# Tensor-engine warm-up before the first tile's transposes, paced by the embedding gathers

A Trainium2 kernel in raw Bass, reviewed for correctness before it was run.

## The reference

~~~python
import numpy as np
import jax
import jax.numpy as jnp
def _softmax(x, axis=-1):
    return jax.nn.softmax(x, axis=axis)
def _gelu(x):
    return jax.nn.gelu(x, approximate=True)
def _silu(x):
    return jax.nn.silu(x)
def _sigmoid(x):
    return jax.nn.sigmoid(x)
def _layernorm(x, axis=-1, eps=1e-05):
    m = jnp.mean(x, axis=axis, keepdims=True)
    v = jnp.var(x, axis=axis, keepdims=True)
    return (x - m) / jnp.sqrt(v + eps)
def _scatter_add(tgt, idx, src, axis=0):
    return tgt.at[idx].add(src)
def _segment_sum(src, seg, n):
    return jax.ops.segment_sum(src, seg, n)
kernel_name = 'mk_dlrm_tower_d1_rec_r8_5aebca'
def setup_inputs(seed: int=0):
    np.random.seed(seed)
    _w = jnp.asarray
    def _rec_inputs():
        import jax
        import jax.numpy as jnp
        _tk = jax.random.key(seed)
        dense_ctx = jax.random.normal(jax.random.fold_in(_tk, 190), (2048, 16), jnp.float32)
        ids = jnp.stack([jax.random.randint(jax.random.fold_in(_tk, 200 + f), (2048,), 0, v, jnp.int32) for f, v in enumerate([1250, 1250, 125000, 125000, 12500, 125000, 125000, 125000, 1250, 12500, 12500, 12500, 12500, 12500, 1000, 1000, 125000, 12500, 1000, 1000, 1250, 12500, 1250, 12500, 12500, 1250, 125000, 125000, 1250, 1250, 12500, 12500, 12500, 125000, 125000, 1250, 125000, 1250, 1250])], axis=1)
        tbl_0 = 0.05 * jax.random.normal(jax.random.fold_in(_tk, 500 + 0), (1250, 16), jnp.float32)
        tbl_1 = 0.05 * jax.random.normal(jax.random.fold_in(_tk, 500 + 1), (1250, 16), jnp.float32)
        tbl_2 = 0.05 * jax.random.normal(jax.random.fold_in(_tk, 500 + 2), (125000, 16), jnp.float32)
        tbl_3 = 0.05 * jax.random.normal(jax.random.fold_in(_tk, 500 + 3), (125000, 16), jnp.float32)
        tbl_4 = 0.05 * jax.random.normal(jax.random.fold_in(_tk, 500 + 4), (12500, 16), jnp.float32)
        tbl_5 = 0.05 * jax.random.normal(jax.random.fold_in(_tk, 500 + 5), (125000, 16), jnp.float32)
        tbl_6 = 0.05 * jax.random.normal(jax.random.fold_in(_tk, 500 + 6), (125000, 16), jnp.float32)
        tbl_7 = 0.05 * jax.random.normal(jax.random.fold_in(_tk, 500 + 7), (125000, 16), jnp.float32)
        tbl_8 = 0.05 * jax.random.normal(jax.random.fold_in(_tk, 500 + 8), (1250, 16), jnp.float32)
        tbl_9 = 0.05 * jax.random.normal(jax.random.fold_in(_tk, 500 + 9), (12500, 16), jnp.float32)
        tbl_10 = 0.05 * jax.random.normal(jax.random.fold_in(_tk, 500 + 10), (12500, 16), jnp.float32)
        tbl_11 = 0.05 * jax.random.normal(jax.random.fold_in(_tk, 500 + 11), (12500, 16), jnp.float32)
        tbl_12 = 0.05 * jax.random.normal(jax.random.fold_in(_tk, 500 + 12), (12500, 16), jnp.float32)
        tbl_13 = 0.05 * jax.random.normal(jax.random.fold_in(_tk, 500 + 13), (12500, 16), jnp.float32)
        tbl_14 = 0.05 * jax.random.normal(jax.random.fold_in(_tk, 500 + 14), (1000, 16), jnp.float32)
        tbl_15 = 0.05 * jax.random.normal(jax.random.fold_in(_tk, 500 + 15), (1000, 16), jnp.float32)
        tbl_16 = 0.05 * jax.random.normal(jax.random.fold_in(_tk, 500 + 16), (125000, 16), jnp.float32)
        tbl_17 = 0.05 * jax.random.normal(jax.random.fold_in(_tk, 500 + 17), (12500, 16), jnp.float32)
        tbl_18 = 0.05 * jax.random.normal(jax.random.fold_in(_tk, 500 + 18), (1000, 16), jnp.float32)
        tbl_19 = 0.05 * jax.random.normal(jax.random.fold_in(_tk, 500 + 19), (1000, 16), jnp.float32)
        tbl_20 = 0.05 * jax.random.normal(jax.random.fold_in(_tk, 500 + 20), (1250, 16), jnp.float32)
        tbl_21 = 0.05 * jax.random.normal(jax.random.fold_in(_tk, 500 + 21), (12500, 16), jnp.float32)
        tbl_22 = 0.05 * jax.random.normal(jax.random.fold_in(_tk, 500 + 22), (1250, 16), jnp.float32)
        tbl_23 = 0.05 * jax.random.normal(jax.random.fold_in(_tk, 500 + 23), (12500, 16), jnp.float32)
        tbl_24 = 0.05 * jax.random.normal(jax.random.fold_in(_tk, 500 + 24), (12500, 16), jnp.float32)
        tbl_25 = 0.05 * jax.random.normal(jax.random.fold_in(_tk, 500 + 25), (1250, 16), jnp.float32)
        tbl_26 = 0.05 * jax.random.normal(jax.random.fold_in(_tk, 500 + 26), (125000, 16), jnp.float32)
        tbl_27 = 0.05 * jax.random.normal(jax.random.fold_in(_tk, 500 + 27), (125000, 16), jnp.float32)
        tbl_28 = 0.05 * jax.random.normal(jax.random.fold_in(_tk, 500 + 28), (1250, 16), jnp.float32)
        tbl_29 = 0.05 * jax.random.normal(jax.random.fold_in(_tk, 500 + 29), (1250, 16), jnp.float32)
        tbl_30 = 0.05 * jax.random.normal(jax.random.fold_in(_tk, 500 + 30), (12500, 16), jnp.float32)
        tbl_31 = 0.05 * jax.random.normal(jax.random.fold_in(_tk, 500 + 31), (12500, 16), jnp.float32)
        tbl_32 = 0.05 * jax.random.normal(jax.random.fold_in(_tk, 500 + 32), (12500, 16), jnp.float32)
        tbl_33 = 0.05 * jax.random.normal(jax.random.fold_in(_tk, 500 + 33), (125000, 16), jnp.float32)
        tbl_34 = 0.05 * jax.random.normal(jax.random.fold_in(_tk, 500 + 34), (125000, 16), jnp.float32)
        tbl_35 = 0.05 * jax.random.normal(jax.random.fold_in(_tk, 500 + 35), (1250, 16), jnp.float32)
        tbl_36 = 0.05 * jax.random.normal(jax.random.fold_in(_tk, 500 + 36), (125000, 16), jnp.float32)
        tbl_37 = 0.05 * jax.random.normal(jax.random.fold_in(_tk, 500 + 37), (1250, 16), jnp.float32)
        tbl_38 = 0.05 * jax.random.normal(jax.random.fold_in(_tk, 500 + 38), (1250, 16), jnp.float32)
        _rk = jax.random.fold_in(_tk, 7)
        W_top1 = 0.0606339 * jax.random.normal(jax.random.fold_in(_tk, 801), (272, 512), jnp.float32)
        W_top2 = 0.0441942 * jax.random.normal(jax.random.fold_in(_tk, 802), (512, 256), jnp.float32)
        W_top3 = 0.0625 * jax.random.normal(jax.random.fold_in(_tk, 803), (256, 1), jnp.float32)
        b_top1 = jnp.zeros((512,), jnp.float32)
        b_top2 = jnp.zeros((256,), jnp.float32)
        return (dense_ctx, ids, tbl_0, tbl_1, tbl_2, tbl_3, tbl_4, tbl_5, tbl_6, tbl_7, tbl_8, tbl_9, tbl_10, tbl_11, tbl_12, tbl_13, tbl_14, tbl_15, tbl_16, tbl_17, tbl_18, tbl_19, tbl_20, tbl_21, tbl_22, tbl_23, tbl_24, tbl_25, tbl_26, tbl_27, tbl_28, tbl_29, tbl_30, tbl_31, tbl_32, tbl_33, tbl_34, tbl_35, tbl_36, tbl_37, tbl_38, W_top1, b_top1, W_top2, b_top2, W_top3)
    dense_ctx, ids, tbl_0, tbl_1, tbl_2, tbl_3, tbl_4, tbl_5, tbl_6, tbl_7, tbl_8, tbl_9, tbl_10, tbl_11, tbl_12, tbl_13, tbl_14, tbl_15, tbl_16, tbl_17, tbl_18, tbl_19, tbl_20, tbl_21, tbl_22, tbl_23, tbl_24, tbl_25, tbl_26, tbl_27, tbl_28, tbl_29, tbl_30, tbl_31, tbl_32, tbl_33, tbl_34, tbl_35, tbl_36, tbl_37, tbl_38, W_top1, b_top1, W_top2, b_top2, W_top3 = _rec_inputs()
    def _L0_rec_setup():
        import jax, jax.numpy as jnp
        import numpy as np
        B, F0, D = (256, 39, 16)
        LAYER_SIZES = [128, 128, 128]
        key = jax.random.key(seed)
        ks = jax.random.split(key, 1 + 2 * len(LAYER_SIZES))
        inputs = jax.random.normal(ks[0], (B, F0, D), dtype=jnp.float32)
        out = {'inputs': inputs}
        field_nums = [F0]
        for i, size in enumerate(LAYER_SIZES):
            fk = field_nums[-1]
            fan_in = F0 * fk
            scale = np.sqrt(2.0 / (fan_in + size)).astype(np.float32)
            out[f'w{i}'] = jax.random.normal(ks[1 + 2 * i], (F0, fk, size), dtype=jnp.float32) * scale
            out[f'b{i}'] = jnp.zeros((size,), dtype=jnp.float32)
            field_nums.append(size // 2)
        return out
    _L0_rec_all = _L0_rec_setup()
    _L0_rec_in = {k: v for k, v in _L0_rec_all.items() if k in ('w0', 'w1', 'w2', 'b0', 'b1', 'b2')}
    del _L0_rec_all
    return {'dense_ctx': dense_ctx, 'ids': ids, 'tbl_0': tbl_0, 'tbl_1': tbl_1, 'tbl_2': tbl_2, 'tbl_3': tbl_3, 'tbl_4': tbl_4, 'tbl_5': tbl_5, 'tbl_6': tbl_6, 'tbl_7': tbl_7, 'tbl_8': tbl_8, 'tbl_9': tbl_9, 'tbl_10': tbl_10, 'tbl_11': tbl_11, 'tbl_12': tbl_12, 'tbl_13': tbl_13, 'tbl_14': tbl_14, 'tbl_15': tbl_15, 'tbl_16': tbl_16, 'tbl_17': tbl_17, 'tbl_18': tbl_18, 'tbl_19': tbl_19, 'tbl_20': tbl_20, 'tbl_21': tbl_21, 'tbl_22': tbl_22, 'tbl_23': tbl_23, 'tbl_24': tbl_24, 'tbl_25': tbl_25, 'tbl_26': tbl_26, 'tbl_27': tbl_27, 'tbl_28': tbl_28, 'tbl_29': tbl_29, 'tbl_30': tbl_30, 'tbl_31': tbl_31, 'tbl_32': tbl_32, 'tbl_33': tbl_33, 'tbl_34': tbl_34, 'tbl_35': tbl_35, 'tbl_36': tbl_36, 'tbl_37': tbl_37, 'tbl_38': tbl_38, 'W_top1': W_top1, 'b_top1': b_top1, 'W_top2': W_top2, 'b_top2': b_top2, 'W_top3': W_top3, 'L0_rec_w0': _L0_rec_in['w0'], 'L0_rec_w1': _L0_rec_in['w1'], 'L0_rec_w2': _L0_rec_in['w2'], 'L0_rec_b0': _L0_rec_in['b0'], 'L0_rec_b1': _L0_rec_in['b1'], 'L0_rec_b2': _L0_rec_in['b2']}
def reference(dense_ctx, ids, tbl_0, tbl_1, tbl_2, tbl_3, tbl_4, tbl_5, tbl_6, tbl_7, tbl_8, tbl_9, tbl_10, tbl_11, tbl_12, tbl_13, tbl_14, tbl_15, tbl_16, tbl_17, tbl_18, tbl_19, tbl_20, tbl_21, tbl_22, tbl_23, tbl_24, tbl_25, tbl_26, tbl_27, tbl_28, tbl_29, tbl_30, tbl_31, tbl_32, tbl_33, tbl_34, tbl_35, tbl_36, tbl_37, tbl_38, W_top1, b_top1, W_top2, b_top2, W_top3, L0_rec_w0, L0_rec_w1, L0_rec_w2, L0_rec_b0, L0_rec_b1, L0_rec_b2):
    import jax
    import jax.numpy as jnp
    def _L0_rec_ref(inputs, w0, w1, w2, b0, b1, b2):
        import jax, jax.numpy as jnp
        import numpy as np
        B, F0, D = (256, 39, 16)
        LAYER_SIZES = [128, 128, 128]
        x0 = inputs
        xk = inputs
        params = [(w0, b0), (w1, b1), (w2, b2)]
        n_layers = len(params)
        direct = []
        for idx, (W, b) in enumerate(params):
            z = jnp.einsum('bhd,bkd,hks->bsd', x0, xk, W) + b[None, :, None]
            z = jax.nn.relu(z)
            if idx != n_layers - 1:
                half = z.shape[1] // 2
                xk = z[:, :half, :]
                direct.append(z[:, half:, :])
            else:
                direct.append(z)
        logit = jnp.sum(jnp.concatenate(direct, axis=1), axis=-1)
        return logit
    e = jnp.stack([tbl_0[ids[:, 0]], tbl_1[ids[:, 1]], tbl_2[ids[:, 2]], tbl_3[ids[:, 3]], tbl_4[ids[:, 4]], tbl_5[ids[:, 5]], tbl_6[ids[:, 6]], tbl_7[ids[:, 7]], tbl_8[ids[:, 8]], tbl_9[ids[:, 9]], tbl_10[ids[:, 10]], tbl_11[ids[:, 11]], tbl_12[ids[:, 12]], tbl_13[ids[:, 13]], tbl_14[ids[:, 14]], tbl_15[ids[:, 15]], tbl_16[ids[:, 16]], tbl_17[ids[:, 17]], tbl_18[ids[:, 18]], tbl_19[ids[:, 19]], tbl_20[ids[:, 20]], tbl_21[ids[:, 21]], tbl_22[ids[:, 22]], tbl_23[ids[:, 23]], tbl_24[ids[:, 24]], tbl_25[ids[:, 25]], tbl_26[ids[:, 26]], tbl_27[ids[:, 27]], tbl_28[ids[:, 28]], tbl_29[ids[:, 29]], tbl_30[ids[:, 30]], tbl_31[ids[:, 31]], tbl_32[ids[:, 32]], tbl_33[ids[:, 33]], tbl_34[ids[:, 34]], tbl_35[ids[:, 35]], tbl_36[ids[:, 36]], tbl_37[ids[:, 37]], tbl_38[ids[:, 38]]], axis=1)
    z = _L0_rec_ref(e, L0_rec_w0, L0_rec_w1, L0_rec_w2, L0_rec_b0, L0_rec_b1, L0_rec_b2)
    z = z.reshape(z.shape[0], -1)
    h = jnp.concatenate([z, dense_ctx], axis=1)
    h = jnp.maximum(h @ W_top1 + b_top1, 0.0)
    h = jnp.maximum(h @ W_top2 + b_top2, 0.0)
    y = h @ W_top3
    return y
_drawn_inputs = setup_inputs
def setup_inputs(seed=0):
    import zlib
    import numpy as np
    out = dict(_drawn_inputs(seed))
    spreads = {'b_top1': (0.0, 2.0),
     'b_top2': (0.0, 2.0),
     'L0_rec_b0': (0.0, 0.346),
     'L0_rec_b1': (0.0, 0.527),
     'L0_rec_b2': (0.0, 0.8)}
    factors = {'tbl_0': 8.0,
     'tbl_1': 8.0,
     'tbl_2': 8.0,
     'tbl_3': 8.0,
     'tbl_4': 8.0,
     'tbl_5': 8.0,
     'tbl_6': 8.0,
     'tbl_7': 8.0,
     'tbl_8': 8.0,
     'tbl_9': 8.0,
     'tbl_10': 8.0,
     'tbl_11': 8.0,
     'tbl_12': 8.0,
     'tbl_13': 8.0,
     'tbl_14': 8.0,
     'tbl_15': 8.0,
     'tbl_16': 8.0,
     'tbl_17': 8.0,
     'tbl_18': 8.0,
     'tbl_19': 8.0,
     'tbl_20': 8.0,
     'tbl_21': 8.0,
     'tbl_22': 8.0,
     'tbl_23': 8.0,
     'tbl_24': 8.0,
     'tbl_25': 8.0,
     'tbl_26': 8.0,
     'tbl_27': 8.0,
     'tbl_28': 8.0,
     'tbl_29': 8.0,
     'tbl_30': 8.0,
     'tbl_31': 8.0,
     'tbl_32': 8.0,
     'tbl_33': 8.0,
     'tbl_34': 8.0,
     'tbl_35': 8.0,
     'tbl_36': 8.0,
     'tbl_37': 8.0,
     'tbl_38': 8.0,
     'L0_rec_w0': 8.0,
     'L0_rec_w1': 6.219,
     'L0_rec_w2': 4.701,
     'dense_ctx': 8.0}
    for name, (base, spread) in spreads.items():
        noise = np.random.default_rng([zlib.crc32(name.encode()), seed]).standard_normal(out[name].shape)
        drawn = base * np.exp(spread * noise) if base else spread * noise
        out[name] = jnp.asarray(drawn.astype(out[name].dtype))
    for name, factor in factors.items():
        out[name] = (out[name] * factor).astype(out[name].dtype)
    return out
~~~

## The kernel before

This version passed the check below.

Parts that the change does not touch are left out, as marked.

~~~python
import concourse.bass as bass
from concourse import mybir
from contextlib import ExitStack
F32 = mybir.dt.float32
F32R = mybir.dt.float32r
I32 = mybir.dt.int32
ALU = mybir.AluOpType
ACT = mybir.ActivationFunctionType
BATCH, NF, D, S, K1 = 2048, 39, 16, 128, 64
DENSE, H1, H2 = 16, 512, 256
GAP = 32
DX = 3 * GAP
TB = 128
TILES = BATCH // TB
DC = 4
CPT = D // DC
N = DC * TB
R2 = 2 * NF
FORMS = NF * (NF + 1) // 2
R0 = 128
FULL0 = FORMS // R0
T0 = FULL0 + 1
REST = FORMS - FULL0 * R0
PARTS = 3
REST0 = (PARTS - 1) * GAP + REST
LOWS = slice(0, REST)
ROWS = slice(2 * GAP, 2 * GAP + NF)
assert 0 < REST <= GAP
T1 = 20
PAIRS = T1 // 2
PRE = 4
WARM = 37
L1B, L2, STEPS = PAIRS - PRE, PAIRS, 2 * PAIRS
KIND = "GVPVGPVGVPVGVGVGVGVP"
SPL = [k for k in range(STEPS) if KIND[k] != "P"]
PLAIN = [k for k in range(STEPS) if KIND[k] == "P"]
NS = len(SPL)
PRING, HRING = 4, 4
XSLOTS = PAIRS + PRE
TRANSPOSE_AT, X2_AT = 0, 3
SUM_AT = [3, 5, 7, 9, 11, 13, 15]
SQUARE_AT = [6, 7, 10, 12, 14, 16, 18]
CONTRACT_AT = [6, 8, 10, 12, 14, 16, 19]
REST_AT = 17
DIRECT0_AT, UPPER0_AT, LOWER0_AT, RELU2_AT, DIRECT1_AT, RELU1_AT = 2, 3, 4, 5, 8, 8
HIGH_AT, FULL_AT, LOW_AT = 15, 17, 18
FOLD0A_AT, FOLD0_AT, FOLD1A_AT, FOLD1_AT = 14, (12, 14, 16, 18), 8, (6, 8, 10, 12)
FOLDS = 5
COL1 = (0, 1, 0, 2)
AUX = 1 + T0
SCRATCH = 4
SINGLE = 2 * PRE + 3
TURN = [(i + PRE) % PAIRS for i in range(PAIRS)]
SINGLE_STEPS = [k for k in range(STEPS) if TURN[k % PAIRS] == SINGLE // 2]
assert all(k in SPL for k in SINGLE_STEPS)
CHUNKS = TILES * CPT
D0, D1 = slice(0, DC), slice(DC, D)
NEXT_IDS_AT = (2, 0)
GATHERS = [[1, 2, 3, 5, 9, 14, 16, 18, 19], [1, 2, 3, 5, 6, 8, 9, 10],
           [1, 2, 3, 5, 6, 9, 10, 12, 14, 16, 18, 19], [1, 2, 3, 5, 6, 8, 9, 10, 18, 19]]
ORDER = [(-1, k) for k in range(L1B, L2)] + [(i, k) for i in range(CHUNKS) for k in range(STEPS)
                                             if not (i == CHUNKS - 1 and L1B <= k < L2)]
def counts(kinds):
    table, n = {}, 0
    for i in range(-1, CHUNKS):
        for k in range(STEPS):
            n += KIND[k] in kinds and (i, k) in STEPSET
            table[i, k] = n
    return table
STEPSET = set(ORDER)
STEP, SPLITS, ONPOOL, ONDVE, PLAINS, STORED = (counts(kinds) for kinds in ("GVP", "GV", "G", "V", "P", "GP"))
STORED_STEPS = [o for o in ORDER if KIND[o[1]] != "V"]
SPLIT_STEPS = [o for o in ORDER if KIND[o[1]] != "P"]
def upto(T, ref, table, c, k):
    i = CPT * ref + c
    per = table[2 * CPT - 1, STEPS - 1] - table[CPT - 1, STEPS - 1]
    return T * per + table[i, k] - ref * per
def p_slot(ref, c, k):
    return (STORED[CPT * ref + c, k] - 1) % PRING
def h_slot(ref, c, k):
    return (SPLITS[CPT * ref + c, k] - 1) % HRING
def p_user(ref, c, k):
    n = STORED[CPT * ref + c, k] - 1 - PRING
    return None if n < 0 else (STORED_STEPS[n][0] - CPT * ref, STORED_STEPS[n][1])
def h_user(ref, c, k):
    n = SPLITS[CPT * ref + c, k] - 1 - HRING
    return None if n < 0 else (SPLIT_STEPS[n][0] - CPT * ref, SPLIT_STEPS[n][1])
READS = AUX - 1
PER = dict(aux=AUX * CPT, reads=READS * CPT)
def x_slot(chunk, p):
    return PRE * (chunk % 2) + p if p < PRE else PRE + p
def field(t, j):
    return NF - 1 if t == SINGLE else 2 * t + j - (2 if t > SINGLE else 0)
def fills(T, c, p):
    return 2 * T + c // 2 + 1 if p < PRE else CPT * T + c + 1
def build(nc, ids, tables, x0_dram, sel0_d, inc_d, w0a_d, w0b_d, w1_d, w2_d, b_d, dense_d, wt1_d, wx_d, bt1_d, wt2_d, bt2_d,
          wt3_d, out):
    ctx = ExitStack()
    with ctx:
        def sb(name, shape, dt=F32):
            return ctx.enter_context(nc.sbuf_tensor(name, shape, dt))
        def pb(name, shape):
            return ctx.enter_context(nc.psum_tensor(name, shape, F32))
        def sem(name):
            return ctx.enter_context(nc.semaphore(name))
        ids_sb = sb("ids_sb", [TB, TILES, NF], I32)
        idx = sb("idx", [TB, NF], I32)
        emb = sb("emb", [TB, NF, D])
        emb_h = sb("emb_h", [TB, NF, D], F32R)
        emb2 = sb("emb2", [TB, D, 2, NF])
        x2 = sb("x2", [R2, N], F32R)
        sel0 = sb("sel0", [128, 2 * N], F32R)
        rows = sb("rows", [ROWS.stop, N])
        sq = sb("sq", [R0, 2, N])
        sqx = sb("sqx", [REST0, N], F32R)
        xb = sb("xb", [128, XSLOTS, 2, N])
        P = sb("P", [128, PRING, 2, N])
        Ph = sb("Ph", [128, HRING, 2, N], F32R)
        Pl = sb("Pl", [128, HRING, 2, N], F32R)
        w0 = sb("w0", [R0, FULL0, S])
        w0x = sb("w0x", [REST0, S], F32R)
        wp = sb("wp", [128, len(PLAIN), 2, S])
        wh = sb("wh", [128, NS, 2, S], F32R)
        wl = sb("wl", [128, NS, 2, S], F32R)
        bias = sb("bias", [S, 3])
        dense0 = sb("dense0", [DX, 2 * N], F32R)
        dir0 = sb("dir0", [128, CPT, N])
        dir1 = sb("dir1", [128, CPT - 1, N])
        feat = sb("feat", [128, 2, BATCH])
        ident = sb("ident", [128, 128])
        wt3 = sb("wt3", [128, H2 // 128])
        bt1 = sb("bt1", [128, H1 // 128])
        bt2 = sb("bt2", [128, H2 // 128])
        rows_sb, rest_sq = rows[ROWS, :], rows[LOWS, :]
        xflat = xb[:, :, :, :].rearrange("p q j n -> p (q j n)")
        at = [0]
        def stage(rows, a, b):
            at[0] += a * b
            return xflat[0:rows, at[0] - a * b:at[0]].rearrange("p (a b) -> p a b", b=b)
        sel = sel0[0:R2, 0:T0 * R0].rearrange("p (t r) -> p t r", r=R0)
        sel0_st, inc = stage(R2, T0, R0), stage(R0, T0, NF)
        w0a_st, w0b_st = stage(R0, T0, S), stage(R0, T0, S)
        assert at[0] + NS * 2 * S <= XSLOTS * 2 * N
        at[0] = XSLOTS * 2 * N - NS * 2 * S
        assert at[0] >= 2 * PRE * 2 * N
        w_st = stage(128, NS, 2 * S).rearrange("p q (j m) -> p q j m", j=2)
        xt = xb[:, :, :, :].rearrange("p q j n -> p (q j) n")
        wt1 = xt[:, 0:2, :]
        wt2 = xt[:, 2:4, :].rearrange("p a (b n) -> p (a b) n", n=H2)
        wx_st = xt[0:DX, 4, :]
        dense_st = xt[0:DX, 16:20, :].rearrange("p t n -> p (t n)")
        y_sb = xt[0:1, 12:16, :].rearrange("p t n -> p (t n)")
        h1 = xt[:, 20:28, :].rearrange("p (u m) n -> p u m n", u=2)
        h2 = xt[:, 8:12, :].rearrange("p (u m) n -> p u m n", u=2)
        W1_SLOTS = (0, 4, 5, 6)
        assert SPL[0] == 0 and all(L1B <= SPL[q] < L2 for q in W1_SLOTS[1:])
        W1_PARTS = ((slice(0, 1), slice(0, 256)), (slice(4, 7), slice(256, 1024)))
        wt1_flat = wt1.rearrange("p t n -> p (t n)")
        wx = emb_h[0:DX, :, :].rearrange("p f d -> p (f d)")[:, 0:H1]
        def wt1_part(w, t, m):
            q, j = divmod(t * (H1 // 128) + m, 2)
            return w[:, W1_SLOTS[q], j, :]
        def wt1_cols(w, slots):
            return w[:, slots].rearrange("p q j m -> p (q j m)")
        ps = pb("ps", [128, 8, N])
        z1_ps = ps[:, 0:2, :]
        z2_ps = ps[:, 2, :]
        z0_ps = ps[:, 3:5, :]
        aux_ps = ps[:, 5, :]
        p_ps = ps[:, 6:8, :]
        early_ps = [(ps[:, 6, :], ps[:, 7, :], aux_ps, ps[:, 7, :], aux_ps, ps[:, 7, :], aux_ps),
                    (ps[:, 2, :], ps[:, 1, :], aux_ps, ps[:, 1, :], aux_ps, ps[:, 1, :], aux_ps)]
        m1_ps, m2_ps, m3_ps = ps[:, 4:8, :], ps[:, 0:2, :], ps[:, 3, :]
        ids_in = sem("ids_in")
        weights_in = sem("weights_in")
        parts_made = sem("parts_made")
        weights_made = sem("weights_made")
        incident = sem("incident")
        idx_ready = sem("idx_ready")
        gathered = sem("gathered")
        emb_high = sem("emb_high")
        emb_low = sem("emb_low")
        emb_full = sem("emb_full")
        first_high = sem("first_high")
        first_full = sem("first_full")
        first_low = sem("first_low")
        first_x = sem("first_x")
        settled = sem("settled")
        aux_ready = sem("aux_ready")
        aux_read = sem("aux_read")
        rows_ready = sem("rows_ready")
        rows_written = sem("rows_written")
        rows_settled = sem("rows_settled")
        xb_in = [sem(f"xb_in_{q}") for q in range(XSLOTS)]
        products = sem("products")
        rounded = sem("rounded")
        low_dve = sem("low_dve")
        low_pool = sem("low_pool")
        plain_done = sem("plain_done")
        split_done = sem("split_done")
        rest_high = sem("rest_high")
        rest_square = sem("rest_square")
        rest_ready = sem("rest_ready")
        squares_done = sem("squares_done")
        xk1_ready = sem("xk1_ready")
        xk2_ready = sem("xk2_ready")
        xk1_upper = sem("xk1_upper")
        xk2_upper = sem("xk2_upper")
        z0_read = sem("z0_read")
        z1_read = sem("z1_read")
        z2_read = sem("z2_read")
        folds0 = sem("folds0")
        folds1 = sem("folds1")
        dense_in = sem("dense_in")
        mlp_in = sem("mlp_in")
        mlp_high = sem("mlp_high")
        mlp_low = sem("mlp_low")
        dense_high = sem("dense_high")
        dense_low = sem("dense_low")
        feat_high = sem("feat_high")
        feat_low = sem("feat_low")
        m1_ready = sem("m1_ready")
# ... lines 223 to 237 left out
        FREED = (0, 1, 2, 3)
# ... lines 239 to 246 left out
        def _(sp):
# ... lines 248 to 255 left out
            def write_rows(T, c):
                sp.wait_ge(rows_ready, T * CPT + c + 1)
                sp.dma_start(x0_dram[c % SCRATCH, 0:NF, :], rows_sb).then_inc(rows_written, 16)
                sp.wait_ge(rows_written, 16 * (T * CPT + c + 1))
                sp.sem_inc(rows_settled, 1)
# ... lines 261 to 303 left out
        def _(pool):
# ... lines 305 to 315 left out
            def gather(f):
                pool.indirect_dma_start(emb[:, f, :], None, tables[f],
                                        bass.IndirectOffsetOnAxis(ap=idx[:, f:f + 1], axis=0))\
                    .then_inc(gathered, 16)
            def low(T, ref, c, k):
                pool.wait_ge(rounded, upto(T, ref, SPLITS, c, k))
# ... lines 322 to 351 left out
            take_ids(0)
            for f in range(NF):
                gather(f)
            def next_ids(T):
# ... lines 356 to 400 left out
            late, soon = len(GATHERS[0]), len(GATHERS[1])
            cut = NF - late - soon
            assert sum(map(len, GATHERS)) == NF
            start, middle, rest = range(0, cut), range(cut, cut + late), range(cut + late, NF)
            assert cut + late - early2 == len(GATHERS[0]) + len(FOLD1_AT)
            tile(0, 0, (range(early2, cut + late), rest, start), first=True)
# ... lines 407 to 414 left out
        def _(act):
# ... lines 416 to 420 left out
            def high_emb(T):
                act.wait_ge(gathered, (T + 1) * (16 * NF))
                act.activation(emb_h[:, :, :], emb[:, :, :], ACT.Copy).then_inc(emb_high, 1)
            def full_emb(T):
                act.activation(emb2[:, :, 0, :], emb[:, :, :].rearrange("p f d -> p d f"), ACT.Copy)\
                    .then_inc(emb_full, 1)
            def copy_x(T, number):
                act.wait_ge(aux_ready, T * PER["aux"] + number + 1)
                act.activation(rows_sb, aux_ps[0:NF], ACT.Copy).then_inc(rows_ready, 1)
                act.activation(x2[:, :], aux_ps[0:R2], ACT.Copy).then_inc(aux_read, 1)
            def square(T, number, t, bank=aux_ps):
# ... lines 432 to 454 left out
            def part(x, d):
                return x[:, :, d].rearrange("p f d -> p d f")
            act.wait_ge(gathered, 16 * NF)
            act.activation(emb_h[:, :, D0], emb[:, :, D0], ACT.Copy).then_inc(first_high, 1)
            act.activation(emb2[:, D0, 0, :], part(emb, D0), ACT.Copy).then_inc(first_full, 1)
            act.activation(emb_h[:, :, D1], emb[:, :, D1], ACT.Copy).then_inc(emb_high, 1)
            act.wait_ge(aux_ready, 1)
            act.activation(x2[:, :], aux_ps[0:R2], ACT.Copy).then_inc(first_x, 1)
            act.activation(rows_sb, aux_ps[0:NF], ACT.Copy).then_inc(rows_ready, 1)
            act.wait_ge(rows_ready, 1)
            act.sem_inc(aux_read, 1)
# ... lines 466 to 580 left out
                        if s >= 3:
                            act.wait_ge(m3_ready, s - 2)
                        act.activation(h2[:, (s - 1) % 2, m, :], m2_ps[:, m, :], ACT.Relu,
                                       bias=bt2[:, m:m + 1]).then_inc(m2_read, 1)
                if s >= 2:
                    act.wait_ge(m3_ready, s - 1)
                    act.activation(y_sb[:, (s - 2) * N:(s - 1) * N], m3_ps[0:1, :], ACT.Copy).then_inc(m3_read, 1)
        @block.vector
        def _(dve):
            dve.wait_ge(weights_in, 16 * n_loads)
            dve.tensor_tensor(w0a_st, w0a_st, w0b_st, ALU.add).then_inc(weights_made, 1)
            dve.wait_ge(weights_made, 1)
            dve.tensor_scalar(w0[:, :, :], w0a_st[:, 0:FULL0], 0.5, None, ALU.mult).then_inc(weights_made, 1)
            dve.tensor_scalar(w0b_st[:, FULL0], w0a_st[:, FULL0], 0.5, None, ALU.mult).then_inc(weights_made, 1)
            dve.wait_ge(parts_made, 3)
            part = slice(GAP, GAP + REST)
            dve.tensor_tensor(w0x[part, :], w0b_st[part, FULL0], w0x[part, :], ALU.subtract).then_inc(weights_made, 1)
            dve.wait_ge(incident, 1)
            dve.scalar_tensor_tensor(out=w0[0:NF, 0, :], in0=aux_ps[0:NF, 0:S], scalar=-0.5, in1=w0a_st[0:NF, 0, :],
                                     op0=ALU.mult, op1=ALU.add).then_inc(weights_made, 1)
            def product(T, ref, c, k):
                x = x_slot(c + (L1B <= k < L2), TURN[k % PAIRS])
                xk = z0_ps[:, c % 2] if k < L1B else z0_ps[:, (c + 1) % 2] if k < L2 else z1_ps[:, c % 2]
                p = p_ps
                if KIND[k] != "V":
                    p = P[:, p_slot(ref, c, k)]
                    user = p_user(ref, c, k)
                    if user and KIND[user[1]] == "G":
                        dve.wait_ge(low_pool, upto(T, ref, ONPOOL, *user))
                    elif user:
                        dve.wait_ge(plain_done, upto(T, ref, PLAINS, *user))
                elif ONDVE[CPT * ref + c, k] > 1:
                    dve.wait_ge(low_dve, upto(T, ref, ONDVE, c, k) - 1)
                dve.tensor_tensor(p, xb[:, x], xk.unsqueeze(1).broadcast_to([128, 2, N]), ALU.mult)\
                    .then_inc(products, 1)
            def low(T, ref, c, k):
                dve.wait_ge(rounded, upto(T, ref, SPLITS, c, k))
                dve.tensor_tensor(Pl[:, h_slot(ref, c, k)], p_ps, Ph[:, h_slot(ref, c, k)], ALU.subtract)\
                    .then_inc(low_dve, 1)
            def rest_low(chunk):
                dve.wait_ge(rest_high, chunk + 1)
                dve.wait_ge(rest_square, chunk + 1)
                dve.tensor_tensor(sqx[LOWS, :], rest_sq, sqx[LOWS, :], ALU.subtract).then_inc(rest_ready, 1)
            def lower(layer, z, made):
                dve.tensor_scalar(z, z, bias[lo, layer:layer + 1], 0.0, ALU.add, ALU.max).then_inc(made, 1)
            def part(x, d):
                return x[:, :, d].rearrange("p f d -> p d f")
            dve.wait_ge(first_high, 1)
            dve.tensor_tensor(emb2[:, D0, 1, :], part(emb, D0), part(emb_h, D0), ALU.subtract).then_inc(first_low, 1)
            dve.wait_ge(emb_high, 1)
            dve.tensor_tensor(emb2[:, D1, 1, :], part(emb, D1), part(emb_h, D1), ALU.subtract).then_inc(emb_low, 1)
            dve.tensor_copy(emb2[:, D1, 0, :], part(emb, D1)).then_inc(emb_full, 1)
            dve.wait_ge(parts_made, 2)
            dve.tensor_tensor(wl[:, :, :, :], w_st, wh[:, :, :, :], ALU.subtract).then_inc(weights_made, 1)
            dve.wait_ge(weights_made, 6)
            for k in SINGLE_STEPS:
                q = SPL.index(k)
                dve.tensor_copy(wh[K1:, q, 1, :], wl[K1:, q, 1, :]).then_inc(weights_made, 1)
            def low_weights():
                dve.wait_ge(mlp_high, 1)
                r = slice(2 * GAP, DX)
                dve.tensor_tensor(wx[r], wx_st[r], wx[r], ALU.subtract).then_inc(mlp_low, 1)
                for i, (slots, cols) in enumerate(W1_PARTS):
                    dve.wait_ge(mlp_high, i + 2)
                    dve.tensor_tensor(wt1_cols(wl, slots), wt1_flat[:, cols], wt1_cols(wh, slots), ALU.subtract)\
                        .then_inc(mlp_low, 1)
            rest_low(0)
            dve.wait_ge(squares_done, 1)
            lower(0, z0_ps[lo, 0], xk1_upper)
            dve.wait_ge(xk1_ready, 1)
            waiting = None
            for s in range(PRE):
                dve.wait_ge(xb_in[s], 32)
                product(0, 0, -1, L1B + s)
                if s == PRE - 1:
                    rest_low(1)
                if waiting:
                    low(*waiting)
                waiting = (0, 0, -1, L1B + s) if KIND[L1B + s] == "V" else None
            if waiting:
                low(*waiting)
            def tile(T, ref, first=False, last=False):
                for c in range(CPT):
                    end = last and c == CPT - 1
                    waiting = None
                    for k in range(STEPS):
                        if (CPT * ref + c, k) not in STEPSET:
                            if waiting:
                                low(*waiting)
                                waiting = None
                            if k == L2 - 1:
                                low_weights()
                                dve.wait_ge(plain_done, PLAINS[CHUNKS - 1, L1B - 1])
                                dve.wait_ge(split_done, SPLITS[CHUNKS - 1, L1B - 1])
                                lower(1, z1_ps[lo, (CPT - 1) % 2], xk2_upper)
                            continue
                        if k == L1B:
                            dve.wait_ge(xk1_ready, T * CPT + c + 2)
                        if k == L2:
                            dve.wait_ge(xk2_ready, T * CPT + c + 1)
                        if k < L2:
                            ch, p = (c, PRE + k) if k < L1B else (c + 1, k - L1B)
                            dve.wait_ge(xb_in[x_slot(ch, p)], 32 * fills(T, ch, p))
                        product(T, ref, c, k)
                        if waiting:
                            low(*waiting)
                        waiting = (T, ref, c, k) if KIND[k] == "V" else None
                    if waiting:
                        low(*waiting)
            tile(0, 0, first=True)
            with dve.Fori(1, TILES - 1) as T:
                tile(T, 1)
            tile(TILES - 1, TILES - 1, last=True)
            def low_feat(s):
                dve.wait_ge(split_done, ring_left(s))
                dve.wait_ge(feat_high, s + 1)
                dve.tensor_tensor(Pl[:, feat_slot(s)], feat_block(s), Ph[:, feat_slot(s)], ALU.subtract).then_inc(feat_low, 1)
            def low_dense(i):
                r = slice(GAP, 2 * GAP)
                dve.wait_ge(dense_high, i + 1)
                dve.tensor_tensor(dense[i][r], dense_st[r, i * 2 * N:(i + 1) * 2 * N], dense[i][r], ALU.subtract)\
                    .then_inc(dense_low, 1)
            low_dense(0)
            low_feat(0)
            low_dense(1)
            for s in range(1, blocks):
                low_feat(s)
        @block.tensor
        def _(pe):
            def transposes(quarter):
                for d in range(DC):
                    m = pe.transpose(aux_ps[0:R2, d * TB:(d + 1) * TB],
                                     emb2[:, quarter * DC + d, :, :].rearrange("p a f -> p (a f)"), ident[:, :])
                m.then_inc(aux_ready, 1)
            def sums(t, bank=aux_ps):
                r = R0 if t < FULL0 else REST0
                pe.matmul(bank[0:r], sel[:, t, 0:r], x2[:, :], start=True, stop=True)\
                    .then_inc(aux_ready, 1)
            def contract0(t, bank, start, stop):
                if t < FULL0:
                    m = pe.matmul(z0_ps[:, bank], w0[:, t, :], sq[:, t % 2, :], start=start, stop=stop)
                else:
                    m = pe.matmul(z0_ps[:, bank], w0x[:, :], sqx[:, :], start=start, stop=stop)
                if stop:
                    m.then_inc(squares_done, 1)
            def z_of(c, k):
                return z1_ps[:, c % 2] if k < L1B else z1_ps[:, (c + 1) % 2] if k < L2 else z2_ps
            def plain(T, ref, c, k, stop):
                pe.wait_ge(products, upto(T, ref, STEP, c, k))
                for j in range(2):
                    m = pe.matmul(z_of(c, k), wp[:, PLAIN.index(k), j, :], P[:, p_slot(ref, c, k), j, :],
                                  start=k in (L1B, L2) and j == 0, stop=stop and j == 1)
                m.then_inc(plain_done, 1)
            def high(T, ref, c, k):
                q, twice = SPL.index(k), k in SINGLE_STEPS
                pe.wait_ge(rounded, upto(T, ref, SPLITS, c, k))
                for j in range(2):
                    for i, w in enumerate((wh,) if twice and j else (wh, wl)):
                        pe.matmul(z_of(c, k), w[:, q, j, :], Ph[:, h_slot(ref, c, k), j, :],
                                  start=k in (L1B, L2) and i + j == 0, stop=False)
            def low(T, ref, c, k, stop):
                q = SPL.index(k)
                if KIND[k] == "G":
                    pe.wait_ge(low_pool, upto(T, ref, ONPOOL, c, k))
                else:
                    pe.wait_ge(low_dve, upto(T, ref, ONDVE, c, k))
                for j in range(2):
                    m = pe.matmul(z_of(c, k), wh[:, q, j, :], Pl[:, h_slot(ref, c, k), j, :], start=False,
                                  stop=stop and j == 1)
                m.then_inc(split_done, 1)
            def contract(T, ref, c, k, late):
                group_end = k in (L1B - 1, STEPS - 1)
                if KIND[k] == "P":
                    plain(T, ref, c, k, group_end and not late)
                else:
                    high(T, ref, c, k)
                if late:
                    low(T, ref, *late, group_end and KIND[k] == "P")
                if KIND[k] == "P":
                    return None
                if group_end:
                    low(T, ref, c, k, True)
                    return None
                return c, k
            pe.wait_ge(weights_in, 16 * n_loads)
            pe.wait_ge(weights_made, 1)
            for t in range(T0):
                rows = slice(0, R0 if t < FULL0 else REST)
                m = pe.matmul(aux_ps[0:NF, 0:S], inc[rows, t, :], w0a_st[rows, t, :], start=t == 0, stop=t == T0 - 1)
            m.then_inc(incident, 1)
            for i in range(WARM):
                pe.matmul(z1_ps[:, 0], wp[:, 0, 0, :], wp[:, 0:2].rearrange("p q j m -> p (q j m)"), start=True, stop=True)
            pe.wait_ge(weights_made, 5)
            pe.wait_ge(parts_made, 1)
            pe.wait_ge(idx_ready, 2)
            pe.wait_ge(first_full, 1)
            pe.wait_ge(first_low, 1)
            late = None
            for g in range(2):
                if g:
                    pe.wait_ge(weights_made, 8)
                    pe.wait_ge(emb_full, 1)
                    pe.wait_ge(emb_low, 1)
                transposes(g)
                if g:
                    pe.wait_ge(aux_read, READS + 1)
                else:
                    pe.wait_ge(first_x, 1)
                for i, t in enumerate((FULL0, 0, 1)):
                    if i == 2 and not g:
                        pe.wait_ge(aux_read, 1)
                    sums(t, early_ps[g][i])
                for t in range(FULL0):
                    if g and t < PRE:
                        late = contract(0, 0, -1, L1B + t, late)
                    pe.wait_ge(aux_read, READS * g + 2 + t)
                    contract0(t, g, t == 0, False)
                    if t + 2 < FULL0:
                        sums(t + 2, early_ps[g][t + 3])
                pe.wait_ge(rest_ready, g + 1)
                contract0(FULL0, g, False, True)
            assert not late
            def tile(T, ref, first=False, last=False):
                late = None
                for c in range(CPT):
                    no0 = last and c >= 2
                    for k in range(STEPS):
                        number = AUX * (c + 2)
                        aux = T * PER["reads"] + READS * (c + 2)
                        if k == TRANSPOSE_AT and not no0:
                            pe.wait_ge(emb_full, T + 1 + (c + 2) // CPT)
                            pe.wait_ge(emb_low, T + 1 + (c + 2) // CPT)
                            pe.wait_ge(aux_read, aux)
                            pe.wait_ge(rest_square, T * CPT + c + 2)
                            transposes((c + 2) % CPT)
                        if k in CONTRACT_AT and not no0:
                            t, opens = CONTRACT_AT.index(k), k == min(CONTRACT_AT)
                            if opens:
                                pe.wait_ge(products, upto(T, ref, STEP, c, L1B - 1))
                            if t < FULL0:
                                pe.wait_ge(aux_read, aux + 2 + t)
                            else:
                                pe.wait_ge(rest_ready, T * CPT + c + 3)
                            contract0(t, c % 2, opens, t == T0 - 1)
                        if k in SUM_AT and not no0:
                            t = SUM_AT.index(k)
                            pe.wait_ge(aux_read, aux + 1 + t)
                            sums(t)
                        if (CPT * ref + c, k) not in STEPSET:
                            continue
                        if k == L2:
                            pe.wait_ge(z2_read, T * CPT + c)
                        late = contract(T, ref, c, k, late)
                assert not late
            tile(0, 0, first=True)
            with pe.Fori(1, TILES - 1) as T:
                tile(T, 1)
            tile(TILES - 1, TILES - 1, last=True)
            pe.wait_ge(mlp_low, 3)
            for s in range(blocks + 2):
                if s < blocks:
                    pe.wait_ge(dense_low, s // 2 + 1)
                    pe.wait_ge(feat_low, s + 1)
                    for m in range(H1 // 128):
                        if s:
                            pe.wait_ge(m1_read, 4 * (s - 1) + m + 1)
                        o_, ms = m1_ps[:, m, :], slice(m * 128, (m + 1) * 128)
                        pe.matmul(o_, wx[:, ms], dense[s // 2][:, s % 2 * N:(s % 2 + 1) * N], start=True, stop=False)
                        for t in range(2):
                            for w, x in ((wh, Ph), (wl, Ph), (wh, Pl)):
                                i = pe.matmul(o_, wt1_part(w, t, m), x[:, feat_slot(s), t, :], start=False, stop=t == 1 and x is Pl)
                        i.then_inc(m1_ready, 1)
                if 1 <= s <= blocks:
                    pe.wait_ge(m1_read, 4 * s)
                    for m in range(H2 // 128):
                        if s >= 2:
                            pe.wait_ge(m2_read, 2 * (s - 2) + m + 1)
                        for t in range(H1 // 128):
                            i = pe.matmul(m2_ps[:, m, :], wt2[:, t, m * 128:(m + 1) * 128], h1[:, (s - 1) % 2, t, :],
                                          start=t == 0, stop=t == H1 // 128 - 1)
                        i.then_inc(m2_ready, 1)
                if s >= 2:
                    pe.wait_ge(m2_read, 2 * (s - 1))
                    if s >= 3:
                        pe.wait_ge(m3_read, s - 2)
                    for t in range(H2 // 128):
                        i = pe.matmul(m3_ps[0:1, :], wt3[:, t:t + 1], h2[:, (s - 2) % 2, t, :],
                                      start=t == 0, stop=t == H2 // 128 - 1)
                    i.then_inc(m3_ready, 1)
def kernel(**inputs):
    import numpy as np
    import concourse.bacc as bacc
    from concourse.bass_utils import run_bass_kernel_spmd
    a = {k: np.ascontiguousarray(v) for k, v in inputs.items()}
    sel0 = np.zeros((2, NF, T0, R0), np.float32)
    inc = np.zeros((R0, T0, NF), np.float32)
    w = a["L0_rec_w0"]
    w0a = np.zeros((R0, T0, S), w.dtype)
    w0b = np.zeros((R0, T0, S), w.dtype)
    for e in range(FORMS):
        offset, i = divmod(e, NF)
        j = (i + offset) % NF
        t, r0 = divmod(e, R0)
        for r in ([r0] if t < FULL0 else [r0 + GAP * part for part in range(PARTS)]):
            sel0[:, i, t, r] = 1
            sel0[:, j, t, r] = 1
            w0a[r, t] = w[i, j]
            if offset:
                w0b[r, t] = w[j, i]
        if offset:
            inc[r0, t, i] = 1
            inc[r0, t, j] = 1
    def tiled(w):
        p = w[[field(t, j) for t in range(T1) for j in range(2)]]
        return np.ascontiguousarray(p.reshape(T1, 2 * K1, S).transpose(1, 0, 2))
    def stacked(x):
        p = np.zeros((3, GAP, x.shape[1]), x.dtype)
        p[:, :DENSE] = x
        return p.reshape(DX, -1)
    arrays = {
        "ids": a["ids"],
        "sel0": sel0.reshape(R2, T0, R0), "inc": inc, "w0a": w0a, "w0b": w0b,
        "w1": tiled(a["L0_rec_w1"]), "w2": tiled(a["L0_rec_w2"]),
        "b": np.ascontiguousarray(np.stack([a["L0_rec_b0"], a["L0_rec_b1"], a["L0_rec_b2"]], axis=1)),
        "dense": stacked(a["dense_ctx"].T),
        "wt1": a["W_top1"], "wx": stacked(a["W_top1"][256:]), "bt1": np.ascontiguousarray(a["b_top1"].reshape(H1 // 128, 128).T),
        "wt2": a["W_top2"], "bt2": np.ascontiguousarray(a["b_top2"].reshape(H2 // 128, 128).T),
        "wt3": np.ascontiguousarray(a["W_top3"].reshape(H2 // 128, 128).T),
    }
    names = list(arrays)
    for f in range(NF):
        arrays[f"tbl_{f}"] = a[f"tbl_{f}"]
    nc = bacc.Bacc("TRN2", target_bir_lowering=False, num_devices=1)
    ap = {k: nc.dram_tensor(f"{k}_in", v.shape, mybir.dt.from_np(v.dtype), kind="ExternalInput").ap()
          for k, v in arrays.items()}
    out = nc.dram_tensor("y_out", (BATCH, 1), F32, kind="ExternalOutput").ap()
    x0_dram = nc.dram_tensor("x0_dram", (SCRATCH, NF, N), F32, kind="Internal").ap()
    build(nc, ap["ids"], [ap[f"tbl_{f}"] for f in range(NF)], x0_dram, *[ap[k] for k in names[1:]], out)
    return run_bass_kernel_spmd(nc, [{f"{k}_in": v for k, v in arrays.items()}], core_ids=[0]).results[0]["y_out"]
~~~

## The change

The TensorEngine idles while the 39 embedding gathers of the first tile arrive, so its clock can fall back before the first transposes. The fixed burst of 37 dummy matmuls is replaced by 38, each held until one more gather has landed according to `gathered`. The dummy work is thereby spread over the whole gather phase and ends just before the real work begins, whatever the gathers take. The results of the dummies in `z1_ps[:, 0]` are discarded.

~~~diff
--- before.py
+++ after.py
@@ -28,9 +28,8 @@
 assert 0 < REST <= GAP
 T1 = 20
 PAIRS = T1 // 2
 PRE = 4
-WARM = 37
 L1B, L2, STEPS = PAIRS - PRE, PAIRS, 2 * PAIRS
 KIND = "GVPVGPVGVPVGVGVGVGVP"
 SPL = [k for k in range(STEPS) if KIND[k] != "P"]
 PLAIN = [k for k in range(STEPS) if KIND[k] == "P"]
@@ -767,9 +766,10 @@
             for t in range(T0):
                 rows = slice(0, R0 if t < FULL0 else REST)
                 m = pe.matmul(aux_ps[0:NF, 0:S], inc[rows, t, :], w0a_st[rows, t, :], start=t == 0, stop=t == T0 - 1)
             m.then_inc(incident, 1)
-            for i in range(WARM):
+            for f in range(NF - 1):
+                pe.wait_ge(gathered, 16 * (f + 1))
                 pe.matmul(z1_ps[:, 0], wp[:, 0, 0, :], wp[:, 0:2].rearrange("p q j m -> p (q j m)"), start=True, stop=True)
             pe.wait_ge(weights_made, 5)
             pe.wait_ge(parts_made, 1)
             pe.wait_ge(idx_ready, 2)
~~~

## The check

The check is the build for the chip, then a run in the instruction-level simulator with its race detector on. The run must end, and the outputs must be finite and agree with the reference within bounds. The ways it can end:

A. it passes
B. a data race: two accesses to the same memory (SBUF, PSUM or DRAM) that nothing orders, a PSUM bank conflict among them
C. a semaphore race: a wait that different increments can meet, or an increment or clear that is not ordered with a wait and can change what the wait sees
D. deadlock or hang: instructions wait on each other for ever, whether the build finds the cycle, the simulator stops, or the run times out
E. NaN or inf turns up in an output or on the way
F. wrong values: finite, but they differ from the reference by more than the check allows
G. a read of memory that was never written or still holds another tile's data, or an access out of bounds
H. the build refuses the kernel: no space, an operand or instruction that the hardware rules do not allow, or a check of the builder such as low-precision accumulation
I. the chip stops the program with an error

## The review, before the run

**What changed.** Only PE's prologue changes. `WARM` is gone, and no other shown use of it remains. The dummy matmul itself is unchanged. New is `pe.wait_ge(gathered, 16 * (f + 1))` for f = 0..37, which gives thresholds 16, 32, ..., 608.

**Deadlock.** The gathers run on Pool after `take_ids(0)`, in `for f in range(NF): gather(f)`. The dummies increment nothing, so no wait counts an increment of theirs. PE already needed all 39 gathers further down: `pe.wait_ge(first_full, 1)` follows ACT's `act.wait_ge(gathered, 16 * NF)`. The `incident` increment, which DVE needs, still comes before the loop. The largest threshold, 608, is below the total of 624. No cycle is added.

**PSUM bank 0.** The dummies write `z1_ps[:, 0]`. The early sums use banks 6, 7, 5, 2 and 1, and z0 uses 3 and 4. The next writer of bank 0 is PE itself in `contract(0, 0, -1, L1B + t, late)`, whose first matmul has `start=True`. PE keeps its matmuls in order, and the first readers of z1 wait for later PE increments. Safe.

**Operands.** `wp` is read after `pe.wait_ge(weights_in, 16 * n_loads)`, as before. `PLAIN` has four entries (steps 2, 5, 9, 19), so `wp[:, 0:2]` is in range. The moving operand has 2·2·128 = 512 columns, one bank. Shapes and dtypes are those of the version that passed.

**Numerics.** No dummy result is used, and the real z1 group starts with a clearing matmul. The values should not change.

**The semaphore `gathered`.** This place deserves the least trust. All 39 indirect DMAs use it: `pool.indirect_dma_start(...).then_inc(gathered, 16)`. The loop that issues them has no wait between two gathers, so many can be in flight together. The waits shown before the change ask only for a full batch, `(T + 1) * (16 * NF)` or `16 * NF`. Such a total has one meaning: every gather issued so far has landed.

The new waits take intermediate values. The Trainium skill, "DMA: Bandwidth & Descriptors", says that a DMA's 16 increments come from engines that finish independently. It adds that with two DMAs in flight on one semaphore, a threshold meant for the earlier one can be filled partly by the later one.

At threshold 16, gather 0 may have posted 12 increments and gather 1 four; or, if whole DMAs are counted, gather 1 may be the one that completed. Threshold 32 can likewise be met by several pairs of gathers. No line orders the increments of gather f before those of gather f+1. Each of the 38 thresholds leaves at least one gather outstanding that could have supplied the count.

The dummies read no byte of `emb`, so the ambiguity is harmless to data: PE would only start a dummy at another moment. A race detector that judges waits on their own does not know that. The surrounding code appears written for such a rule. It has one `xb_in` semaphore per slot, separate `low_dve` and `low_pool`, separate `xk1_ready` and `xk1_upper`, and waits for the whole of `weights_in`.

**The case for passing.** All gathers are issued from Pool on one software queue. If the detector takes completions of one queue as ordered, each threshold names exactly one gather. Nothing in the shown code establishes that order, and the skill page denies it for DMAs through the same engine or queue.

**Data race.** The later waits on `first_full`, `first_low`, `emb_full` and `emb_low` still protect the transposes. No consumer takes the intermediate waits as permission to read, so a memory race is unlikely.

**Build.** The waits are constants on an existing semaphore in straight-line code, and the matmul form is already accepted.

Chances: A 27%, B 2%, C 65%, D 2%, E 1%, F 1%, G 1%, H 1%, I 0%.

Forecast: C

## The result

The version failed with a semaphore race.

~~~text
SemaphoreRace: PE (I-4105) waits for semaphore $106 gathered >= 16, which can be met by Pool (I-481) (incremented it to 16) and also by Pool (I-553) (incremented it to 400): on hardware the wait may pass after either.
~~~

## The repair

A later version passed the same check. Against the failing version:

~~~diff
--- before.py
+++ after.py
@@ -23,18 +23,19 @@
 REST = FORMS - FULL0 * R0
 PARTS = 3
 REST0 = (PARTS - 1) * GAP + REST
 LOWS = slice(0, REST)
 ROWS = slice(2 * GAP, 2 * GAP + NF)
 assert 0 < REST <= GAP
 T1 = 20
 PAIRS = T1 // 2
 PRE = 4
+PACE = 3
 L1B, L2, STEPS = PAIRS - PRE, PAIRS, 2 * PAIRS
 KIND = "GVPVGPVGVPVGVGVGVGVP"
 SPL = [k for k in range(STEPS) if KIND[k] != "P"]
 PLAIN = [k for k in range(STEPS) if KIND[k] == "P"]
 NS = len(SPL)
 PRING, HRING = 4, 4
 XSLOTS = PAIRS + PRE
 TRANSPOSE_AT, X2_AT = 0, 3
 SUM_AT = [3, 5, 7, 9, 11, 13, 15]
@@ -171,18 +172,19 @@
                     (ps[:, 2, :], ps[:, 1, :], aux_ps, ps[:, 1, :], aux_ps, ps[:, 1, :], aux_ps)]
         m1_ps, m2_ps, m3_ps = ps[:, 4:8, :], ps[:, 0:2, :], ps[:, 3, :]
         ids_in = sem("ids_in")
         weights_in = sem("weights_in")
         parts_made = sem("parts_made")
         weights_made = sem("weights_made")
         incident = sem("incident")
         idx_ready = sem("idx_ready")
         gathered = sem("gathered")
+        issued = sem("issued")
         emb_high = sem("emb_high")
         emb_low = sem("emb_low")
         emb_full = sem("emb_full")
         first_high = sem("first_high")
         first_full = sem("first_full")
         first_low = sem("first_low")
         first_x = sem("first_x")
         settled = sem("settled")
         aux_ready = sem("aux_ready")
@@ -345,18 +347,20 @@
                     x, y = buf[:, last, N // 2:N // 2 + TB], buf[:, last, N // 2 + TB:]
                 pool.tensor_tensor(o_, x, y, ALU.add).then_inc(done, 1)
             def fold0(T, stage):
                 fold(dir0, 0, folds0, T, stage, 3, 2)
             def fold1(T, stage):
                 fold(dir1, 1, folds1, T, stage, 2, 0)
             take_ids(0)
             for f in range(NF):
                 gather(f)
+                if f % PACE == PACE - 1:
+                    pool.sem_inc(issued, 1)
             def next_ids(T):
                 pool.wait_ge(emb_full, T)
                 pool.wait_ge(emb_low, T)
                 take_ids(T)
             next_ids(1)
             early, early2 = 11, 18
             for f in range(early):
                 gather(f)
             for k in range(L1B, L2):
@@ -761,20 +765,21 @@
                     low(T, ref, c, k, True)
                     return None
                 return c, k
             pe.wait_ge(weights_in, 16 * n_loads)
             pe.wait_ge(weights_made, 1)
             for t in range(T0):
                 rows = slice(0, R0 if t < FULL0 else REST)
                 m = pe.matmul(aux_ps[0:NF, 0:S], inc[rows, t, :], w0a_st[rows, t, :], start=t == 0, stop=t == T0 - 1)
             m.then_inc(incident, 1)
-            for f in range(NF - 1):
-                pe.wait_ge(gathered, 16 * (f + 1))
+            for i in range(PACE, NF):
+                if i % PACE == 0:
+                    pe.wait_ge(issued, i // PACE)
                 pe.matmul(z1_ps[:, 0], wp[:, 0, 0, :], wp[:, 0:2].rearrange("p q j m -> p (q j m)"), start=True, stop=True)
             pe.wait_ge(weights_made, 5)
             pe.wait_ge(parts_made, 1)
             pe.wait_ge(idx_ready, 2)
             pe.wait_ge(first_full, 1)
             pe.wait_ge(first_low, 1)
             late = None
             for g in range(2):
                 if g:
~~~

## Which parts matter

Each of these was run through the same check:

- only the part of the repair at lines 32 to 32 (from `L1B, L2, STEPS = PAIRS - PRE, PAIRS, 2 * PAIRS`) of the failing version: failed with a semaphore race, as before
- only the part of the repair at lines 180 to 180 (from `emb_high = sem("emb_high")`) of the failing version: failed with a semaphore race, as before
- the repair without its part at lines 354 to 354 (from `def next_ids(T):`) of the failing version: deadlocked ("DeadlockException: Deadlock detected! / simulate(): machine quiescent with 43 timeline(s) still parked — deadlock: /   core 0 I-1468: parked on SemWait { wait: SyncWait { sync_type: semaphore, id: 116, ant_name: Some("aux_ready"), wait_mode: sem_ge_imm, wait_value: Some(1), wait_reg: None }, receive_overhead_ns: 8 }")
- the repair without its part at lines 770 to 771 (from `for f in range(NF - 1):`) of the failing version: failed with a semaphore race, as before

## Why

The fault is the pair of added lines `for f in range(NF - 1):` and `pe.wait_ge(gathered, 16 * (f + 1))`. They use intermediate counts of a semaphore that many DMAs in flight share.

**How the message comes about.**
- Pool runs `for f in range(NF): gather(f)` with no wait between gathers. Each gather ends in `.then_inc(gathered, 16)`, so 39 gathers bring the count to 624.
- The reported wait, `gathered >= 16`, has the threshold of the first trip: f = 0 gives 16·1.
- In the simulated run I-481 brought the count to 16. I-553 brought it to 400, and 400 / 16 = 25, so its increment was the twenty-fifth.
- Nothing orders these completions. Had the DMA of I-553 landed first, its 16 alone would have met the wait. The wait therefore does not name one event, and the detector refuses it.
- The same reasoning covers all 38 thresholds, 16 to 608, since each lies below 624. The tool names only the first.

**Why the older waits pass.** ACT's `act.wait_ge(gathered, 16 * NF)` asks for the full 624, which needs every gather of the batch. The next batch cannot add to the count early. Pool's `next_ids(1)` first waits on `emb_full` and `emb_low`. DVE produces those only after `emb_high`, and ACT increments that after its own full wait.

**What the repair does.** It removes the intermediate waits and adds the semaphore `issued`. Pool executes `pool.sem_inc(issued, 1)` after every third gather: 39 / 3 = 13 increments, from one engine in program order. PE runs i = 3 to 38, which is 36 dummies. It waits at i = 3, 6, ..., 36 for `issued` at 1 to 12. Each of these values is reached by exactly one increment in Pool's order, and 13 increments cover the highest threshold.

This is a cure of the semaphore ambiguity, not a way around the check. It also changes the meaning: PE is now paced by issue, not by landing. That is enough for dummies that read no gathered data, and it would not be enough for a reader of `emb`.

**What the runs of parts decide.**
- Without the new PE loop (the part at lines 770 to 771) the race stays. Replacing the `gathered` waits is the part that removes the race.
- Without the `sem_inc` part the kernel deadlocks. In PE's code order the first `pe.wait_ge(issued, ...)` stands before `transposes(0)`, whose last transpose increments `aux_ready`. Nothing raises `issued`, so PE stops at that wait. The printed instruction then waits in vain for `aux_ready >= 1`. ACT has such a wait, `act.wait_ge(aux_ready, 1)`; the message does not name the engine.
- `PACE = 3` alone and `issued = sem("issued")` alone leave the race as it was. They are declarations that the other two parts use.

The value 3 and the drop from 38 to 36 dummies have no shown bearing on the race. Other values are not run. Dropping the waits and keeping a fixed burst is the earlier version, which passed.

**Not settled.** The message does not say why the detector names the twenty-fifth increment rather than the second. Whether pacing by issue keeps the TensorEngine busy for as long as pacing by landing is not shown.

## On a chip

The ambiguity is real on a chip: the Trainium skill, "DMA: Bandwidth & Descriptors", says the engines that carry a DMA finish independently and that one DMA in flight can fill a count meant for another on the same semaphore. By the code it would do no harm to values, because the dummies read only `wp`, write only `z1_ps[:, 0]`, which the first real matmul there overwrites with `start=True`, and the transposes have their own waits; only the moments at which dummies start would shift. No chip run is shown.

## The review in hindsight

The review forecast the right letter for the right reason. The deciding step was to separate a full-batch total from an intermediate count: "Such a total has one meaning", against "No line orders the increments of gather f before those of gather f+1." It got there by noting that the issuing loop has no wait between gathers. It then kept apart the harmlessness to data and the detector's view of the wait taken alone.

It also held the opposite case open, that completions of one queue might count as ordered, and weighed it against the skill page. The tool's message settles that point against ordering for the two gathers it names.

One detail was narrower than the result. As rival for threshold 16 the review offered the next gather, "gather 1 may be the one that completed", while the tool named the increment that reached 400, the twenty-fifth. The argument already covered this, since it holds for any gather in flight. The review did not trace why the next batch cannot blur the full totals; the `next_ids` waits on `emb_full` and `emb_low` show it.

## What to carry to other kernels

When a change adds a wait on an existing DMA semaphore, list every DMA that may be in flight on it and ask whether the threshold needs all of them. If it needs only some, the wait can have several possible meanings and the detector may report a semaphore race, as it did here, even where the waiting instruction uses none of the data. For mere pacing, count something one engine increments in program order, such as issues. When adding such a semaphore, check that the increments reach the highest threshold, since without them the waiter deadlocks.
